# Sharing the score-block expansion into Aexp between the scalar engine and GpSimd, with GpSimd's value-spread and state-mask steps reordered around the GY stages

A Trainium2 kernel in raw Bass, reviewed for correctness before it was run.

## The reference

~~~python
import numpy as np
import jax
import jax.numpy as jnp
def _softmax(x, axis=-1):
    return jax.nn.softmax(x, axis=axis)
def _gelu(x):
    return jax.nn.gelu(x, approximate=True)
def _silu(x):
    return jax.nn.silu(x)
def _sigmoid(x):
    return jax.nn.sigmoid(x)
def _layernorm(x, axis=-1, eps=1e-05):
    m = jnp.mean(x, axis=axis, keepdims=True)
    v = jnp.var(x, axis=axis, keepdims=True)
    return (x - m) / jnp.sqrt(v + eps)
def _scatter_add(tgt, idx, src, axis=0):
    return tgt.at[idx].add(src)
def _segment_sum(src, seg, n):
    return jax.ops.segment_sum(src, seg, n)
kernel_name = 'mk_adaln_d1_jaxref_r4_f2e7a4'
def setup_inputs(seed: int=0):
    np.random.seed(seed)
    _w = jnp.asarray
    def _L0_attn_setup():
        import jax, jax.numpy as jnp
        import numpy as np
        B, T, C = (2, 512, 256)
        H = 16
        D = C // H
        HID = C // 4
        FF = 4 * C
        def _rms_norm(x):
            eps = jnp.finfo(x.dtype).eps
            return x * jax.lax.rsqrt(jnp.mean(jnp.square(x), axis=-1, keepdims=True) + eps)
        key = jax.random.key(seed)
        ks = jax.random.split(key, 11)
        s = lambda fan_in: 1.0 / np.sqrt(fan_in)
        inp = {'x': jax.random.normal(ks[0], (B, T, C), jnp.float32), 'Wq': jax.random.uniform(ks[1], (C, C), jnp.float32, -s(C), s(C)), 'Wk': jax.random.uniform(ks[2], (C, C), jnp.float32, -s(C), s(C)), 'Wv': jax.random.uniform(ks[3], (C, C), jnp.float32, -s(C), s(C)), 'Wm1': jax.random.uniform(ks[4], (HID, C), jnp.float32, -s(C), s(C)), 'bm1': jax.random.uniform(ks[5], (HID,), jnp.float32, -s(C), s(C)), 'Wm2': jax.random.uniform(ks[6], (H, HID), jnp.float32, -s(HID), s(HID)), 'bm2': jax.random.uniform(ks[7], (H,), jnp.float32, -s(HID), s(HID)), 'Wproj': jax.random.uniform(ks[8], (C, C), jnp.float32, -s(C), s(C)), 'Wfc': jax.random.uniform(ks[9], (FF, C), jnp.float32, -s(C), s(C)), 'Wcp': jax.random.uniform(ks[10], (C, FF), jnp.float32, -s(FF), s(FF))}
        return inp
    _L0_attn_in = _L0_attn_setup()
    def _L0_ffn_setup():
        import jax, jax.numpy as jnp
        import numpy as np
        D_MODEL = 256
        HIDDEN = 512
        MOE_DIM = 64
        N_EXPERTS = 8
        TOP_K = 2
        EXP_HIDDEN = HIDDEN // 2
        B, S = (4, 512)
        key = jax.random.key(seed)
        ks = jax.random.split(key, 20)
        def w(k, shape, fan_in):
            return (jax.random.normal(k, shape, dtype=jnp.float32) / np.sqrt(fan_in)).astype(jnp.float32)
        return {'inputs_embeds': jax.random.normal(ks[0], (B, S, D_MODEL), dtype=jnp.float32), 'enc_w': w(ks[1], (D_MODEL, HIDDEN), D_MODEL), 'enc_b': jnp.zeros((HIDDEN,), jnp.float32), 's2c_w': w(ks[2], (HIDDEN, MOE_DIM), HIDDEN), 's2c_b': jnp.zeros((MOE_DIM,), jnp.float32), 'r_w1': w(ks[3], (MOE_DIM, 64), MOE_DIM), 'r_b1': jnp.zeros((64,), jnp.float32), 'r_w2': w(ks[4], (64, N_EXPERTS), 64), 'r_b2': jnp.zeros((N_EXPERTS,), jnp.float32), 'e_w1': w(ks[5], (N_EXPERTS, MOE_DIM, EXP_HIDDEN), MOE_DIM), 'e_b1': jnp.zeros((N_EXPERTS, EXP_HIDDEN), jnp.float32), 'e_w2': w(ks[6], (N_EXPERTS, EXP_HIDDEN, MOE_DIM), EXP_HIDDEN), 'e_b2': jnp.zeros((N_EXPERTS, MOE_DIM), jnp.float32), 'c2s_w': w(ks[7], (MOE_DIM, HIDDEN), MOE_DIM), 'c2s_b': jnp.zeros((HIDDEN,), jnp.float32), 'dec_w': w(ks[8], (HIDDEN, D_MODEL), HIDDEN), 'dec_b': jnp.zeros((D_MODEL,), jnp.float32), 'ln_g': jnp.ones((D_MODEL,), jnp.float32), 'ln_b': jnp.zeros((D_MODEL,), jnp.float32)}
    _L0_ffn_in = _L0_ffn_setup()
    _L0_c = _w((lambda *s: np.random.randn(*s).astype(np.float32) * 0.05)(2, 256))
    _L0_wmod = _w((lambda *s: np.random.randn(*s).astype(np.float32) * 0.05)(256, 6 * 256) * 256 ** (-0.5))
    _d = {'L0_attn_x': _L0_attn_in['x'], 'L0_attn_Wq': _L0_attn_in['Wq'], 'L0_attn_Wk': _L0_attn_in['Wk'], 'L0_attn_Wv': _L0_attn_in['Wv'], 'L0_attn_Wm1': _L0_attn_in['Wm1'], 'L0_attn_bm1': _L0_attn_in['bm1'], 'L0_attn_Wm2': _L0_attn_in['Wm2'], 'L0_attn_bm2': _L0_attn_in['bm2'], 'L0_attn_Wproj': _L0_attn_in['Wproj'], 'L0_attn_Wfc': _L0_attn_in['Wfc'], 'L0_attn_Wcp': _L0_attn_in['Wcp'], 'L0_ffn_enc_w': _L0_ffn_in['enc_w'], 'L0_ffn_enc_b': _L0_ffn_in['enc_b'], 'L0_ffn_s2c_w': _L0_ffn_in['s2c_w'], 'L0_ffn_s2c_b': _L0_ffn_in['s2c_b'], 'L0_ffn_r_w1': _L0_ffn_in['r_w1'], 'L0_ffn_r_b1': _L0_ffn_in['r_b1'], 'L0_ffn_r_w2': _L0_ffn_in['r_w2'], 'L0_ffn_r_b2': _L0_ffn_in['r_b2'], 'L0_ffn_e_w1': _L0_ffn_in['e_w1'], 'L0_ffn_e_b1': _L0_ffn_in['e_b1'], 'L0_ffn_e_w2': _L0_ffn_in['e_w2'], 'L0_ffn_e_b2': _L0_ffn_in['e_b2'], 'L0_ffn_c2s_w': _L0_ffn_in['c2s_w'], 'L0_ffn_c2s_b': _L0_ffn_in['c2s_b'], 'L0_ffn_dec_w': _L0_ffn_in['dec_w'], 'L0_ffn_dec_b': _L0_ffn_in['dec_b'], 'L0_ffn_ln_g': _L0_ffn_in['ln_g'], 'L0_ffn_ln_b': _L0_ffn_in['ln_b'], 'L0_c': _L0_c, 'L0_wmod': _L0_wmod}
    _x0 = _d['L0_attn_x']
    _d['L0_attn_x'] = jax.random.normal(jax.random.fold_in(jax.random.key(seed), 1), (2, 2048, 256), dtype=_x0.dtype)
    del _x0
    return _d
def reference(L0_attn_x, L0_attn_Wq, L0_attn_Wk, L0_attn_Wv, L0_attn_Wm1, L0_attn_bm1, L0_attn_Wm2, L0_attn_bm2, L0_attn_Wproj, L0_attn_Wfc, L0_attn_Wcp, L0_ffn_enc_w, L0_ffn_enc_b, L0_ffn_s2c_w, L0_ffn_s2c_b, L0_ffn_r_w1, L0_ffn_r_b1, L0_ffn_r_w2, L0_ffn_r_b2, L0_ffn_e_w1, L0_ffn_e_b1, L0_ffn_e_w2, L0_ffn_e_b2, L0_ffn_c2s_w, L0_ffn_c2s_b, L0_ffn_dec_w, L0_ffn_dec_b, L0_ffn_ln_g, L0_ffn_ln_b, L0_c, L0_wmod):
    def _L0_attn_ref(x, Wq, Wk, Wv, Wm1, bm1, Wm2, bm2, Wproj, Wfc, Wcp):
        import jax, jax.numpy as jnp
        import numpy as np
        B, T, C = (2, 512, 256)
        H = 16
        D = C // H
        HID = C // 4
        FF = 4 * C
        def _rms_norm(x):
            eps = jnp.finfo(x.dtype).eps
            return x * jax.lax.rsqrt(jnp.mean(jnp.square(x), axis=-1, keepdims=True) + eps)
        b, t, c = x.shape
        h = Wm2.shape[0]
        d = c // h
        q = (x @ Wq.T).reshape(b, t, h, d)
        k = (x @ Wk.T).reshape(b, t, h, d)
        v = (x @ Wv.T).reshape(b, t, h, d)
        surprise = jax.nn.sigmoid(jnp.maximum(x @ Wm1.T + bm1, 0.0) @ Wm2.T + bm2)
        decay = 1.0 - surprise
        qT = jnp.transpose(q, (1, 0, 2, 3))
        kT = jnp.transpose(k, (1, 0, 2, 3))
        vT = jnp.transpose(v, (1, 0, 2, 3))
        dT = jnp.transpose(decay, (1, 0, 2))
        gT = jnp.transpose(surprise, (1, 0, 2))
        def step(state, inp):
            qt, kt, vt, dt, gt = inp
            state = state * dt[..., None, None] + gt[..., None, None] * (kt[..., :, None] * vt[..., None, :])
            yt = jnp.einsum('bhd,bhde->bhe', qt, state)
            return (state, yt)
        state0 = jnp.zeros((b, h, d, d), x.dtype)
        _, ys = jax.lax.scan(step, state0, (qT, kT, vT, dT, gT))
        y = jnp.transpose(ys, (1, 0, 2, 3)).reshape(b, t, c)
        y = y @ Wproj.T
        yn = _rms_norm(y)
        mlp = jnp.square(jnp.maximum(yn @ Wfc.T, 0.0)) @ Wcp.T
        return y + mlp
    def _L0_ffn_ref(inputs_embeds, enc_w, enc_b, s2c_w, s2c_b, r_w1, r_b1, r_w2, r_b2, e_w1, e_b1, e_w2, e_b2, c2s_w, c2s_b, dec_w, dec_b, ln_g, ln_b):
        import jax, jax.numpy as jnp
        import numpy as np
        D_MODEL = 256
        HIDDEN = 512
        MOE_DIM = 64
        N_EXPERTS = 8
        TOP_K = 2
        EXP_HIDDEN = HIDDEN // 2
        B, S = (4, 512)
        b, s, _ = inputs_embeds.shape
        spikes = jax.nn.sigmoid(inputs_embeds @ enc_w + enc_b)
        cont = spikes.reshape(b * s, -1) @ s2c_w + s2c_b
        rh = jax.nn.relu(cont @ r_w1 + r_b1)
        probs = jax.nn.softmax(rh @ r_w2 + r_b2, axis=-1)
        topw, topi = jax.lax.top_k(probs, TOP_K)
        topw = topw / jnp.sum(topw, axis=-1, keepdims=True)
        comb = jnp.sum(jax.nn.one_hot(topi, N_EXPERTS, dtype=cont.dtype) * topw[..., None], axis=1)
        eh = jax.nn.relu(jnp.einsum('nd,edh->neh', cont, e_w1) + e_b1)
        eo = jnp.einsum('neh,ehd->ned', eh, e_w2) + e_b2
        moe_out = jnp.einsum('ned,ne->nd', eo, comb)
        rates = jax.nn.sigmoid(moe_out @ c2s_w + c2s_b)
        x = rates.reshape(b, s, -1)
        dec = jax.nn.sigmoid(x @ dec_w + dec_b)
        mu = jnp.mean(dec, axis=-1, keepdims=True)
        var = jnp.var(dec, axis=-1, keepdims=True)
        return (dec - mu) * jax.lax.rsqrt(var + 1e-05) * ln_g + ln_b
    x = L0_attn_x
    mod = (_silu(L0_c) @ L0_wmod).reshape(L0_c.shape[0], 6, 1, -1)
    sa, ca, ga, sb, cb, gb = (mod[:, 0], mod[:, 1], mod[:, 2], mod[:, 3], mod[:, 4], mod[:, 5])
    ga = (2 * (ga >= 0) - 1) * jnp.maximum(jnp.abs(ga), 0.25)
    gb = (2 * (gb >= 0) - 1) * jnp.maximum(jnp.abs(gb), 0.25)
    h = _layernorm(x, axis=-1) * (1 + ca) + sa
    x = x + ga * _L0_attn_ref(h, L0_attn_Wq, L0_attn_Wk, L0_attn_Wv, L0_attn_Wm1, L0_attn_bm1, L0_attn_Wm2, L0_attn_bm2, L0_attn_Wproj, L0_attn_Wfc, L0_attn_Wcp)
    h = _layernorm(x, axis=-1) * (1 + cb) + sb
    x = x + gb * _L0_ffn_ref(h, L0_ffn_enc_w, L0_ffn_enc_b, L0_ffn_s2c_w, L0_ffn_s2c_b, L0_ffn_r_w1, L0_ffn_r_b1, L0_ffn_r_w2, L0_ffn_r_b2, L0_ffn_e_w1, L0_ffn_e_b1, L0_ffn_e_w2, L0_ffn_e_b2, L0_ffn_c2s_w, L0_ffn_c2s_b, L0_ffn_dec_w, L0_ffn_dec_b, L0_ffn_ln_g, L0_ffn_ln_b)
    return x
_drawn_inputs = setup_inputs
def setup_inputs(seed=0):
    import zlib
    import numpy as np
    out = dict(_drawn_inputs(seed))
    spreads = {'L0_ffn_enc_b': (0.0, 2.0),
     'L0_ffn_s2c_b': (0.0, 0.8),
     'L0_ffn_r_b1': (0.0, 0.8),
     'L0_ffn_r_b2': (0.0, 0.477),
     'L0_ffn_e_b1': (0.0, 0.8),
     'L0_ffn_e_b2': (0.0, 0.8),
     'L0_ffn_c2s_b': (0.0, 0.596),
     'L0_ffn_dec_b': (0.0, 0.1),
     'L0_ffn_ln_g': (1.0, 0.2),
     'L0_ffn_ln_b': (0.0, 0.348)}
    factors = {'L0_attn_Wm1': 5.522,
     'L0_attn_bm1': 33.545,
     'L0_attn_Wm2': 4.699,
     'L0_attn_bm2': 31.8,
     'L0_ffn_enc_w': 4.534,
     'L0_ffn_r_w1': 3.443}
    for name, (base, spread) in spreads.items():
        noise = np.random.default_rng([zlib.crc32(name.encode()), seed]).standard_normal(out[name].shape)
        drawn = base * np.exp(spread * noise) if base else spread * noise
        out[name] = jnp.asarray(drawn.astype(out[name].dtype))
    for name, factor in factors.items():
        out[name] = (out[name] * factor).astype(out[name].dtype)
    return out
~~~

## The kernel before

This version passed the check below.

Parts that the change does not touch are left out, as marked.

~~~python
import numpy as np
import concourse.bass as bass
from concourse import mybir
from contextlib import ExitStack
BATCH, SEQ, C = 2, 2048, 256
HEADS, HD = 16, 16
HID = 64
FF = 1024
ENC = 512
MOE = 64
NE = 8
EH = 256
P = 128
BLK = 512
NBLK = BATCH * SEQ // BLK
NT = BLK // P
CH = 32
NC = BLK // CH
CT = P // CH
LN_EPS = 1e-5
RMS_EPS = float(np.finfo(np.float32).eps)
WEIGHTS = [
# ... lines 23 to 26 left out
]
SPLIT = [("wcp", 128, 8 * C), ("dec", 128, 4 * C), ("ew2", 128, 2 * NE * MOE), ("s2c", 128, 4 * MOE),
         ("c2s", 65, ENC), ("eb2", 16, MOE)]
ATTN_SPLIT = [("wq", 128, 2 * C), ("wkv", 128, 2 * 2 * C), ("wm1", 128, 2 * HID)]
CONSTS = [
    ("ident", 128, 128), ("headblk", 128, 8), ("later", 128, 128), ("eye32", 128, CH), ("pair", 128, 2),
    ("selP", 16, 2 * 128), ("tie", 128, NE * NE), ("inchunk", 16, CH),
    ("neghalf", 128, NT), ("chunk", 128, CT), ("expert", 16, NE),
]
SETUP = [("wmod", 128, 2 * 6 * C), ("lng", 128, C), ("lnb", 128, C), ("cT", 128, 2 * BATCH)]
def offsets(table):
    out, at = {}, 0
    for name, parts, cols in table:
        out[name] = (at, parts, cols)
        at += cols
    return out, at
WOFF, WCOLS = offsets(WEIGHTS)
COFF, CCOLS = offsets(CONSTS)
SOFF, SCOLS = offsets(SETUP)
VOFF, VCOLS = offsets(SPLIT)
AOFF, ACOLS = offsets(ATTN_SPLIT)
G_PE = ["xT0", "xT1", "m1", "q0", "q1", "kv0", "kv1", "kv2", "kv3", "zf", "zt", "kT0", "kT1", "P0", "P1",
        "dk0", "dk1", "dk2", "dk3", "scores", "U0", "U1", "Y0", "Y1", "Y2", "Y3",
        "proj0", "proj1", "y2a", "y2b"]
G_ACT = ["hT0", "xh0", "hT1", "xh1", "m1s", "q0", "q1", "gf", "gt", "kT0", "kT1", "Vm0", "Vm1", "Ae0", "Vm2", "Vm3", "Ae1", "Ae2", "Ae3", "yT0", "yT1",
         "y2T0", "y2T1", "y2a", "y2b", "sq"]
G_DVE = ["stats", "mv", "xn", "xl0", "xl1", "kv0", "kv1", "kv2", "kv3", "df", "dt", "d0", "d1", "P", "pend", "qP",
         "D0", "D1", "D2", "D3", "A0", "A1", "A2", "A3"] \
    + [f"S{c}" for c in range(2 * NC)]
G_POOL = ["var", "rstd", "Qx", "B0", "B1", "B2", "B3", "G0", "G1", "G2", "G3", "Ks0", "Ks1", "Ks2", "Ks3",
          "Vx0", "Sm0", "Vx1", "Sm1", "Vx2", "Sm2", "Sm3", "Vx3"]
F_PE = ["fc0", "fc1"] + [s for m in range(6) for s in (f"fc{m + 2}", f"cp{m}")] + ["cp6", "cp7", "hT0", "hT1"] \
    + [f"enc{m}" for m in range(4)] + ["s2c", "r1", "r2", "cT"] \
    + [s for e in range(NE) for s in [f"e1_{2 * e}", f"e1_{2 * e + 1}", f"sp{e}"]
       + ([f"e2_{2 * e - 2}", f"e2_{2 * e - 1}"] if e else [])] \
    + ["e2_14", "e2_15", "moe"] + [f"c2s{m}" for m in range(4)] + [f"dec{i}" for i in range(4)]
F_ACT = [s for m in range(8) for s in (f"relu{m}", f"sqh{m}")] + ["hT0", "hT1"] \
    + [s for m in range(4) for s in (f"enc{m}", f"ench{m}")] + ["cont", "c1a", "c1b", "rh", "w1", "cT"] \
    + [s for e in range(NE) for s in (f"eh{2 * e}", f"eh{2 * e + 1}", f"ehh{2 * e}", f"ehh{2 * e + 1}")] + ["mT"] + [s for m in range(4) for s in (f"ra{m}", f"rah{m}")] \
    + [f"dec{i}" for i in range(4)]
F_DVE = [s for m in range(8) for s in (f"sq{m}", f"sql{m}")] + ["ms", "r2"] + [f"t{i}" for i in range(4)] \
    + ["tg", "x1", "stats", "mv", "xn"] + [f"encl{m}" for m in range(4)] + ["c2"] \
    + ["L", "gt", "eq", "eqm", "rank4", "rank", "top1", "top2", "l1", "l2m", "l2", "diff",
       "w2", "cw1", "cw2", "comb", "chi", "clo"] \
    + [s for e in range(NE) for s in (f"ew{2 * e}", f"ew{2 * e + 1}", f"ehl{2 * e}", f"ehl{2 * e + 1}")] \
    + ["mTl"] + [f"ral{m}" for m in range(4)] + ["stats3", "mv3"]
F_POOL = ["var", "rstd", "x1b", "var3", "rstd3", "dn", "g3", "out"]
def done(steps, n, name):
    return n * len(steps) + steps.index(name) + 1
def build(nc, x, w_d, c_d, s_d, v_d, a_d, e_d, out):
    f32, f32r = mybir.dt.float32, mybir.dt.float32r
    ALU, ACT, AX = mybir.AluOpType, mybir.ActivationFunctionType, mybir.AxisListType
    ctx = ExitStack()
    with ctx:
        def sb(name, shape):
            return ctx.enter_context(nc.sbuf_tensor(name, shape, f32))
        def sem(name):
            return ctx.enter_context(nc.semaphore(name))
        W = sb("W", [P, WCOLS])
        K = sb("K", [P, CCOLS])
        def w(name):
# ... lines 88 to 135 left out
        BA = sb("BA", [P, NT, HEADS, CH])
        D = sb("D", [P, NT, HEADS, CH])
        S = sb("S", [P, NC, 2, P])
# ... lines 139 to 153 left out
        R = sb("R", [P, 8, BLK])
# ... lines 155 to 166 left out
        L = sb("L", [P, NT, NE])
# ... lines 168 to 184 left out
        pg_all = ctx.enter_context(nc.psum_tensor("pg", [P, 4, BLK], f32))
        pg = [pg_all[:, i, :] for i in range(4)]
        pf = [ctx.enter_context(nc.psum_tensor(f"pf{i}", [P, BLK], f32)) for i in range(4)]
# ... lines 188 to 197 left out
        PIECES = [(v_d[:, 0:1024], h2T[:, :, :].rearrange(flat), W_hi[:, 0:1024], W_lo[:, 0:1024], None),
# ... lines 199 to 204 left out
        SPLIT_DONE = 2 * len(PIECES)
# ... lines 206 to 208 left out
        MOD = (0, 1, 2, 3, 6, 7, 8, 9)
        SETUP_MOD, SETUP_DVE = 7, 31
# ... lines 211 to 217 left out
        ORDER = ["F1", "G0a", "G0b", "F2", "G1", "F3a", "F3b", "G2", "F4", "G3", "F5", "G5", "G6a", "F6", "G6b", "F7",
# ... lines 219 to 233 left out
        carried = [0]
        def carry_wait(eng):
            if eng is nc.tensor:
                nc.tensor.ldweights(K[:, 0:64].bitcast(mybir.dt.bfloat16), tile_position=(0, 0))
# ... lines 238 to 284 left out
        def _(pe):
# ... lines 286 to 315 left out
            def emit(part, n, b):
                if part == "G1":
                    pe.wait_ge(g_dve, done(G_DVE, n, "xn"))
                    before(n, g_act, G_ACT, "y2b")
                    for h in range(2):
# ... lines 321 to 323 left out
                if part == "G2":
                    pe.wait_ge(g_dve, done(G_DVE, n, "xl1"))
                    for kk in range(2):
                        last = thrice(pg[2][0:HID, :], wm1[0][:, kk, :], wm1[1][:, kk, :], xh[kk], xl[kk], kk == 0, kk == 1)
# ... lines 328 to 341 left out
                if part == "G3":
                    pe.wait_ge(g_dve, done(G_DVE, n, "kv1"))
                    carry_wait(nc.tensor)
                    mm(pg[1][0:HEADS, :], w("wm2")[0:HID, :], m1s[0:HID, :], start=True, stop=True).then_inc(g_pe, 1)
                    for i in range(NT):
                        last = mm(pg[2][:, i * HEADS:(i + 1) * HEADS], m1s[:, i * P:(i + 1) * P], w("wm2"),
                                  start=True, stop=True)
                    last.then_inc(g_pe, 1)
                    pe.wait_ge(g_dve, done(G_DVE, n, "kv3"))
                    for h, bank in ((0, 3), (1, 0)):
                        for i in range(NT):
                            last = tr(pg[bank][:, i * P:(i + 1) * P], kv[:, i, h * P:(h + 1) * P])
                        last.then_inc(g_pe, 1)
                if part == "G5":
                    pe.wait_ge(g_dve, done(G_DVE, n, "P"))
                    pe.wait_ge(g_act, done(G_ACT, n, "gt"))
                    for h in range(2):
                        mm(pg[1 + h][:, :], selP[h], Pf[:, :], start=True, stop=True).then_inc(g_pe, 1)
                if part in ("G6a", "G6b"):
                    pe.wait_ge(g_act, done(G_ACT, n, "kT1"))
                    for i, bank in ((0, 3), (1, 0)) if part == "G6a" else ((2, 1), (3, 2)):
                        pe.wait_ge(g_pool, done(G_POOL, n, f"B{i}"))
                        if i == 2:
                            pe.wait_ge(g_dve, done(G_DVE, n, "qP"))
                        mm(pg[bank][:, :], k("later"), BA[:, i, :, :].rearrange("p h t -> p (h t)"),
                           start=True, stop=True).then_inc(g_pe, 1)
# ... lines 368 to 374 left out
                if part in ("G7a", "G7b", "G7c", "G7d"):
                    if part == "G7a":
                        pe.wait_ge(g_pool, done(G_POOL, n, "Qx"))
                        pe.wait_ge(g_dve, done(G_DVE, n, "D3"))
                        carry_wait(nc.tensor)
                    for ih in {"G7a": (0,), "G7b": (1, 2, 3, 4, 5), "G7c": (6,), "G7d": (7,)}[part]:
                        i, h = ih // 2, ih % 2
                        for c in range(CT):
                            t0 = i * P + c * CH
                            for r in range(4):
                                last = mm(pg[r][c * CH:(c + 1) * CH, i * P + h * 64:i * P + h * 64 + 64],
                                          kT[32 * r:32 * r + 32, h, t0:t0 + CH],
                                          Qx[32 * r:32 * r + 32, h, :, t0:t0 + CH], start=True, stop=True)
                    if part == "G7d":
                        last.then_inc(g_pe, 1)
                if part in ("G8", "G9"):
                    u = int(part == "G9")
                    pe.wait_ge(g_pool, done(G_POOL, n, f"Ks{2 * u + 1}"))
                    pe.wait_ge(g_dve, done(G_DVE, n, f"S{NC - 1}" if u else "A3"))
                    for ii in range(2):
                        i = 2 * u + ii
                        pe.wait_ge(g_act, done(G_ACT, n, f"Vm{i}"))
                        for h in range(2):
                            last = mm(pg[2 * ii + h][:, :], Ks[:, i, h * P:(h + 1) * P], Vm[ii][:, :, h * P:(h + 1) * P],
                                      start=True, stop=True)
                    last.then_inc(g_pe, 1)
                if part[0:2] == "GY":
                    i = int(part[2])
                    if i == 0:
                        pe.wait_ge(g_dve, done(G_DVE, n, f"S{2 * NC - 1}"))
                    pe.wait_ge(g_pool, done(G_POOL, n, ("Sm0", "Sm1", "Sm2", "Vx3")[i]))
                    pe.wait_ge(g_act, done(G_ACT, n, f"Ae{i}"))
                    for h in range(2):
                        for c in range(CT):
                            t0 = i * P + c * CH
                            mm(pg[h][:, t0:t0 + CH], S[:, i * CT + c, h, :], qs[:, h, t0:t0 + CH],
                               start=(c == 0), stop=False, skip_group_check=True)
                        for a in range(8 * h, 8 * h + 8):
                            last = mm(pg[h][:, i * P:(i + 1) * P], Vx[:, h, (a % 8) * P:(a % 8 + 1) * P], Aexp[:, a, :],
                                      start=False, stop=(a == 8 * h + 7), skip_group_check=True)
                    last.then_inc(g_pe, 1)
                if part == "G13":
                    pe.wait_ge(g_act, done(G_ACT, n, "yT1"))
                    for h in range(2):
                        for kk in range(2):
                            last = mm(pg[2 + h][:, :], wproj[:, kk, h * P:(h + 1) * P], hT[:, kk, :],
                                      start=(kk == 0), stop=(kk == 1))
                        last.then_inc(g_pe, 1)
                if part == "G14":
                    pe.wait_ge(g_act, done(G_ACT, n, "y2T1"))
                    for i in range(NT):
                        for h in range(2):
                            last = tr(pg[i // 2][:, (i % 2) * C + h * P:(i % 2) * C + (h + 1) * P],
                                      y2T[:, h, i * P:(i + 1) * P])
                        if i % 2:
                            last.then_inc(g_pe, 1)
                if part in ("F1", "F2"):
                    if part == "F1":
                        if first(n):
                            pe.wait_ge(ffn_loaded, 16)
                            pe.wait_ge(setup_dve, SETUP_DVE)
                            pe.wait_ge(split_done, SPLIT_DONE)
                        pe.wait_ge(g_act, done(G_ACT, n, "y2T1"))
                    for m in (range(4) if part == "F1" else range(4, 8)):
                        if m >= 2:
                            pe.wait_ge(f_act, done(F_ACT, n, f"relu{m - 2}"))
                        else:
                            before(n, f_act, F_ACT, f"dec{m}")
                        for kk in range(2):
# ... lines 444 to 470 left out
                if part == "F7":
                    pe.wait_ge(f_act, done(F_ACT, n, "cont"))
                    carry_wait(nc.tensor)
                    mm(pf[3][0:65, :], w("rw1"), cont[0:64, :], start=True, stop=True).then_inc(f_pe, 1)
                if part == "F8":
# ... lines 476 to 522 left out
                               True, True).then_inc(f_pe, 1)
                if part == "F21":
                    for i in range(NT):
                        for kk in range(4):
                            if i == 0:
                                pe.wait_ge(f_dve, done(F_DVE, n, f"ral{kk}"))
                            t_ = slice(i * P, (i + 1) * P)
                            thrice(pf[(1 + i) % 4][:, 0:C], Rr(kk)[:, t_], Rr(4 + kk)[:, t_], wdec[0][:, kk, :],
                                   wdec[1][:, kk, :], kk == 0, False)
                        mm(pf[(1 + i) % 4][:, 0:C], ones, decb[0], start=False, stop=False, skip_group_check=True)
                        mm(pf[(1 + i) % 4][:, 0:C], ones, decb[1], start=False, stop=True,
                           skip_group_check=True).then_inc(f_pe, 1)
            steps(pe, emit)
        @block.scalar
        def _(act):
            A = nc.scalar.activation
            act.wait_ge(mod_loaded, 32)
            A(silu, cTs, ACT.Sigmoid).then_inc(setup_act, 1)
            act.wait_ge(const_loaded, 16)
            act.wait_ge(gla_loaded, 16)
            act.wait_ge(setup_dve, SETUP_MOD)
            def before(n, sem_, table, name):
                if not first(n):
                    act.wait_ge(sem_, done(table, n - 1, name))
            def mask_v(n, i):
                for c in range(CT):
                    last = A(Vm[i % 2][:, c, :], kv[:, i, C:2 * C], ACT.Copy, scale=k("chunk")[:, c:c + 1])
                last.then_inc(g_act, 1)
            def expand(n, i):
                act.wait_ge(g_dve, done(G_DVE, n, f"A{i}"))
                for c in range(CT):
                    last = A(Aexp[:, :, c * CH:(c + 1) * CH], BA[:, i, :, :], ACT.Copy, scale=k("chunk")[:, c:c + 1])
                last.then_inc(g_act, 1)
            def emit(part, n, b):
                if part == "G1":
                    before(n, g_act, G_ACT, "Vm3")
                    before(n, g_pool, G_POOL, "Vx3")
                    if not first(n):
                        act.wait_ge(f_pe, done(F_PE, n - 1, "cp5"))
                    for h in range(2):
                        act.wait_ge(g_pe, done(G_PE, n, f"xT{h}"))
                        A(xfull[:, h, :], pg[h][:, :], ACT.Identity, scale=modT[:, 2 + h, b:b + 1],
                          bias=modT[:, h, b:b + 1]).then_inc(g_act, 1)
                        act.wait_ge(g_act, done(G_ACT, n, f"hT{h}"))
                        A(xh[h], xfull[:, h, :], ACT.Copy).then_inc(g_act, 1)
                if part == "G2":
                    act.wait_ge(g_pe, done(G_PE, n, "m1"))
                    A(m1s[0:HID, :], pg[2][0:HID, :], ACT.Relu, bias=w("bm1")).then_inc(g_act, 1)
                    for h, bank in ((0, 3), (1, 0)):
                        act.wait_ge(g_pe, done(G_PE, n, f"q{h}"))
                        A(qs[:, h, :], pg[bank][:, :], ACT.Copy).then_inc(g_act, 1)
                if part == "G3":
                    act.wait_ge(g_pe, done(G_PE, n, "zf"))
                    A(gf[:, :], pg[1][0:HEADS, :], ACT.Sigmoid, bias=w("bm2")).then_inc(g_act, 1)
                    act.wait_ge(g_pe, done(G_PE, n, "zt"))
                    A(gt[:, :, :].rearrange("p i h -> p (i h)"), pg[2][:, 0:NT * HEADS], ACT.Sigmoid).then_inc(g_act, 1)
                    for h, bank in ((0, 3), (1, 0)):
                        act.wait_ge(g_pe, done(G_PE, n, f"kT{h}"))
                        A(kT[:, h, :], pg[bank][:, :], ACT.Copy).then_inc(g_act, 1)
                if part == "G5":
                    act.wait_ge(g_dve, done(G_DVE, n, "kv3"))
                    act.wait_ge(g_pe, done(G_PE, n, "P1"))
                    mask_v(n, 0)
                    mask_v(n, 1)
                if part == "G8":
                    act.wait_ge(g_dve, done(G_DVE, n, "A3"))
                    act.wait_ge(g_pool, done(G_POOL, n, "Ks3"))
                    expand(n, 0)
                    act.wait_ge(g_pe, done(G_PE, n, "U0"))
                    mask_v(n, 2)
                    mask_v(n, 3)
                if part in ("GY0", "GY1", "GY2"):
                    act.wait_ge(g_pe, done(G_PE, n, f"Y{part[2]}"))
                    expand(n, int(part[2]) + 1)
                if part == "GY3":
                    act.wait_ge(g_pe, done(G_PE, n, "Y3"))
                    for h in range(2):
                        A(hT[:, h, :], pg[h][:, :], ACT.Copy).then_inc(g_act, 1)
                if part == "G13":
# ... lines 602 to 604 left out
                    for h in range(2):
                        act.wait_ge(g_pe, done(G_PE, n, f"proj{h}"))
                        A(y2T[:, h, :], pg[2 + h][:, :], ACT.Copy).then_inc(g_act, 1)
                if part == "G14":
                    before(n, f_dve, F_DVE, "t3")
                    for a in range(2):
                        act.wait_ge(g_pe, done(G_PE, n, f"y2{'ab'[a]}"))
                        A(y2[:, 2 * a:2 * a + 2, :].rearrange("p i c -> p (i c)"), pg[a][:, :], ACT.Copy).then_inc(g_act, 1)
                    act.wait_ge(g_act, done(G_ACT, n, "y2b"))
                    before(n, f_dve, F_DVE, "ms")
                    act.wait_ge(g_pe, done(G_PE, n, "proj1"))
                    for i in range(NT):
                        last = A(hT[:, i // 2, (i % 2) * C:(i % 2 + 1) * C], y2[:, i, :], ACT.Square,
# ... lines 618 to 692 left out
        def _(dve):
            V = nc.vector
# ... lines 695 to 736 left out
            def mine(table, n, name):
                dve.wait_ge(g_dve if table is G_DVE else f_dve, done(table, n, name))
            def emit(part, n, b):
                if part == "G0a":
# ... lines 741 to 743 left out
                    last.then_inc(g_dve, 1)
                    dve.wait_ge(g_dve, done(G_DVE, n, "stats"))
                    carry_wait(nc.vector)
                    for i in range(NT):
                        last = V.bn_aggr(mv[:, i, :], stat[:, i, :])
                    last.then_inc(g_dve, 1)
                if part == "G0b":
                    mine(G_DVE, n, "mv")
                    dve.wait_ge(g_pool, done(G_POOL, n, "rstd"))
                    before(n, g_pe, G_PE, "scores")
                    for i in range(NT):
# ... lines 755 to 763 left out
                if part == "G2":
                    for i, bank in enumerate((1, 2, 3, 0)):
                        dve.wait_ge(g_pe, done(G_PE, n, f"kv{i}"))
                        V.tensor_copy(kv[:, i, :], pg[bank][:, :]).then_inc(g_dve, 1)
                if part == "G3":
                    dve.wait_ge(g_act, done(G_ACT, n, "gf"))
                    V.tensor_scalar(df[:, :], gf[:, :], -1.0, 1.0, ALU.mult, ALU.add).then_inc(g_dve, 1)
                    dve.wait_ge(g_act, done(G_ACT, n, "gt"))
                    V.tensor_scalar(dt[:, :, :].rearrange("p i h -> p (i h)"), gt[:, :, :].rearrange("p i h -> p (i h)"),
                                    -1.0, 1.0, ALU.mult, ALU.add).then_inc(g_dve, 1)
                    mine(G_DVE, n, "df")
                    V.tensor_tensor(pm[:, 0, :].rearrange("p (c t) -> p c t", t=CH), df[:, :].rearrange("p (c t) -> p c t", t=CH),
                                    k("inchunk").unsqueeze(1).to_broadcast([HEADS, NC, CH]), ALU.mult).then_inc(g_dve, 1)
                    mine(G_DVE, n, "d0")
                    V.tensor_tensor(pm[:, 1, :], df[:, :], pm[:, 0, :], ALU.subtract).then_inc(g_dve, 1)
                    mine(G_DVE, n, "d1")
                    V.tensor_tensor_scan(Pf[:, :], pm[:, 0, :], pm[:, 1, :], 0.0, ALU.mult, ALU.add).then_inc(g_dve, 1)
                if part == "G5":
                    dve.wait_ge(g_pe, done(G_PE, n, "P1"))
                    for h in range(2):
                        last = V.tensor_copy(pend[:, h, :], pg[1 + h][:, CH - 1:BLK:CH])
                    last.then_inc(g_dve, 1)
                    dve.wait_ge(g_pool, done(G_POOL, n, "Qx"))
                    for h in range(2):
                        last = V.tensor_tensor(qs[:, h, :], qs[:, h, :], pg[1 + h][:, :], ALU.mult)
                    last.then_inc(g_dve, 1)
                if part in ("G6a", "G6b"):
                    for i, bank in ((0, 3), (1, 0)) if part == "G6a" else ((2, 1), (3, 2)):
                        dve.wait_ge(g_pe, done(G_PE, n, f"dk{i}"))
                        dve.wait_ge(g_pool, done(G_POOL, n, f"G{i}"))
                        d = D[:, i, :, :].rearrange("p h t -> p (h t)")
                        V.tensor_tensor_scan(d, pg[bank][:, :], d, 0.0, ALU.mult, ALU.add).then_inc(g_dve, 1)
                if part == "G7d":
                    dve.wait_ge(g_pe, done(G_PE, n, "scores"))
                    mine(G_DVE, n, "D3")
                    for i in range(NT):
# ... lines 800 to 803 left out
                if part in ("G8b", "G8c", "G9b", "G9c"):
                    u = ("G8b", "G8c", "G9b", "G9c").index(part)
                    dve.wait_ge(g_pe, done(G_PE, n, f"U{u // 2}"))
                    if u == 2:
                        dve.wait_ge(g_pool, done(G_POOL, n, "Sm0"))
                    for c in range(CT * u, CT * (u + 1)):
                        ii, cc = (c // CT) % 2, c % CT
                        for h in range(2):
# ... lines 812 to 815 left out
                            V.scalar_tensor_tensor(dst, src, pend[:, h, c:c + 1], pg[2 * ii + h][:, cc * P:(cc + 1) * P],
                                                   ALU.mult, ALU.add).then_inc(g_dve, 1)
                if part == "GY0" and first(n):
                    for i, (src, buf, hi, lo, _) in enumerate(PIECES):
# ... lines 820 to 839 left out
                if part == "F3b":
                    V.tensor_scalar(ms[:, :], sumsq[:, :], 1.0 / C, RMS_EPS, ALU.mult, ALU.add).then_inc(f_dve, 1)
                    mine(F_DVE, n, "ms")
                    V.reciprocal(r2[:, :], ms[:, :]).then_inc(f_dve, 1)
                    mine(F_DVE, n, "r2")
                if part == "F3b":
                    if not first(n):
                        dve.wait_ge(stored, n * 16)
                    for i in range(NT):
                        dve.wait_ge(f_pe, done(F_PE, n, "cp7"))
                        V.scalar_tensor_tensor(x1[:, i, :], pf[(3, 0)[i // 2]][:, (i % 2) * C:(i % 2 + 1) * C], r2[:, i:i + 1], y2[:, i, :],
                                               ALU.mult, ALU.add).then_inc(f_dve, 1)
                    mine(F_DVE, n, "t3")
                    V.tensor_tensor(x1[:, :, :], x1[:, :, :], ga[b][:, :].unsqueeze(1).to_broadcast([P, NT, C]), ALU.mult).then_inc(f_dve, 1)
                    mine(F_DVE, n, "tg")
                    V.tensor_tensor(x1[:, :, :], x1[:, :, :], xin[b][:, :, :], ALU.add).then_inc(f_dve, 1)
                    mine(F_DVE, n, "x1")
                    for i in range(NT):
                        last = V.bn_stats(stat2[:, i, :], x1[:, i, :])
                    last.then_inc(f_dve, 1)
                    dve.wait_ge(f_dve, done(F_DVE, n, "stats"))
                    carry_wait(nc.vector)
                    for i in range(NT):
                        last = V.bn_aggr(mv2[:, i, :], stat2[:, i, :])
# ... lines 864 to 878 left out
                if part == "F8":
# ... lines 880 to 889 left out
                    mine(F_DVE, n, "eqm")
                    V.tensor_tensor(cmp[:, 0], cmp[:, 0], cmp[:, 1], ALU.add).then_inc(f_dve, 1)
                    mine(F_DVE, n, "rank4")
                    V.tensor_reduce(rank[:, :, :], cmp[:, 0], AX.X, ALU.add).then_inc(f_dve, 1)
                    mine(F_DVE, n, "rank")
                    for a in range(2):
# ... lines 896 to 899 left out
                    mine(F_DVE, n, "l2m")
                    V.tensor_reduce(sc[:, 1, :], lm[:, :, :], AX.X, ALU.add).then_inc(f_dve, 1)
                    mine(F_DVE, n, "l2")
                    V.tensor_tensor(sc[:, 2, :], sc[:, 0, :], sc[:, 1, :], ALU.subtract).then_inc(f_dve, 1)
                    dve.wait_ge(f_act, done(F_ACT, n, "w1"))
                    V.tensor_scalar(sc[:, 4, :], sc[:, 3, :], -1.0, 1.0, ALU.mult, ALU.add).then_inc(f_dve, 1)
                    mine(F_DVE, n, "w2")
                    V.tensor_tensor(lm[:, :, :], top[:, 0, :, :], sc[:, 3, :].unsqueeze(2).to_broadcast([P, NT, NE]), ALU.mult).then_inc(f_dve, 1)
                    V.tensor_tensor(comb[:, :, :], top[:, 1, :, :], sc[:, 4, :].unsqueeze(2).to_broadcast([P, NT, NE]), ALU.mult).then_inc(f_dve, 1)
                    mine(F_DVE, n, "cw2")
                    V.tensor_tensor(comb[:, :, :], comb[:, :, :], lm[:, :, :], ALU.add).then_inc(f_dve, 1)
                    mine(F_DVE, n, "comb")
                    V.tensor_copy(parts16[:, :, 0, :].bitcast(f32r), comb[:, :, :]).then_inc(f_dve, 1)
# ... lines 913 to 934 left out
                if part == "F21":
# ... lines 936 to 939 left out
                    dve.wait_ge(f_dve, done(F_DVE, n, "stats3"))
                    carry_wait(nc.vector)
                    for i in range(NT):
                        last = V.bn_aggr(mv2[:, i, :], stat2[:, i, :])
                    last.then_inc(f_dve, 1)
                    if last_block(n):
# ... lines 946 to 951 left out
                        for a in range(2):
# ... lines 953 to 955 left out
                            dve.wait_ge(end_dve, 2 * a + 2)
                            V.tensor_tensor(res[:, t_, :], dec[:, t_, :], x1[:, t_, :], ALU.add).then_inc(end_dve, 1)
            steps(dve, emit)
        @block.gpsimd
        def _(pool):
            G = nc.gpsimd
            G.memset(Vx[:, :, :].rearrange("p a b -> p (a b)"), 0.0).then_inc(zeroed, 1)
            pool.wait_ge(zeroed, 1)
            pool.wait_ge(const_loaded, 16)
            def before(n, sem_, table, name):
                if not first(n):
                    pool.wait_ge(sem_, done(table, n - 1, name))
            def rsqrt(mv_, out_, eps, table, sem_, n, a):
                G.tensor_scalar(out_[:, :], mv_[:, :, 1], eps, None, ALU.add).then_inc(sem_, 1)
                pool.wait_ge(sem_, done(table, n, a))
                G.tensor_tensor(out_[:, :], out_[:, :], k("neghalf"), ALU.pow).then_inc(sem_, 1)
            def spread_v(n, i):
                if i:
                    pool.wait_ge(g_pe, done(G_PE, n, f"Y{i - 1}"))
                else:
                    before(n, g_pe, G_PE, "Y3")
                carry_wait(nc.gpsimd)
                G.tensor_scalar(vx_diag, kv[:, i, C:2 * C].rearrange("p (a h d) -> p a h d", a=2, h=8), 1.0, 0.0,
                                ALU.mult, ALU.add).then_inc(g_pool, 1)
            def emit(part, n, b):
                if part == "G0a":
                    pool.wait_ge(g_dve, done(G_DVE, n, "mv"))
                    carry_wait(nc.gpsimd)
                    rsqrt(mv, rstd, LN_EPS, G_POOL, g_pool, n, "var")
                if part == "G3":
                    pool.wait_ge(g_act, done(G_ACT, n, "q1"))
                    carry_wait(nc.gpsimd)
                    for h in range(2):
                        for a in range(2):
                            last = G.tensor_scalar(Qx[:, h, a, :], qs[:, h, :], k("pair")[:, a:a + 1], 0.0, ALU.mult, ALU.add)
                    last.then_inc(g_pool, 1)
                    full = [P, HEADS, CH]
                    eye = k("eye32").unsqueeze(1).to_broadcast(full)
                    pool.wait_ge(g_dve, done(G_DVE, n, "dt"))
                    before(n, g_act, G_ACT, "Ae3")
                    for i in range(NT):
                        G.tensor_tensor(BA[:, i, :, :], eye, dt[:, i, :].unsqueeze(2).to_broadcast(full), ALU.mult).then_inc(g_pool, 1)
                    before(n, g_pe, G_PE, "Y3")
                    for i in range(NT):
                        G.tensor_tensor(D[:, i, :, :], eye, gt[:, i, :].unsqueeze(2).to_broadcast(full), ALU.mult).then_inc(g_pool, 1)
                if part == "G6b":
                    before(n, f_dve, F_DVE, "t3")
                    for i in range(NT):
                        pool.wait_ge(g_dve, done(G_DVE, n, f"D{i}"))
                        full = [P, HEADS, HD]
                        G.tensor_tensor(Ks[:, i, :].rearrange("p (h d) -> p h d", h=HEADS),
                                        kv[:, i, 0:C].rearrange("p (h d) -> p h d", h=HEADS),
                                        D[:, i, :, CH - 1:CH].to_broadcast(full), ALU.mult).then_inc(g_pool, 1)
                def keep_blocks(i):
                    def keep(out_, v):
                        blk = k("headblk").unsqueeze(1).unsqueeze(3).to_broadcast([P, v.shape[1], 8, HD])
                        return G.tensor_tensor(out_.rearrange("p c (h d) -> p c h d", h=8), v.rearrange("p c (h d) -> p c h d", h=8),
                                               blk, ALU.mult)
                    lo = i * CT
                    if i == 0:
                        lo = 1
                        keep(S[:, 0, :, :], carry[b][:, :, :])
                    pool.wait_ge(g_dve, done(G_DVE, n, f"S{2 * CT * i + 2 * CT - 1}"))
                    v = S[:, lo:(i + 1) * CT, :, :].rearrange("p c h m -> p (c h) m")
                    keep(v, v).then_inc(g_pool, 1)
                if part == "G8":
                    spread_v(n, 0)
                if part == "G9":
                    keep_blocks(0)
                if part == "GY0":
                    spread_v(n, 1)
                    keep_blocks(1)
                if part == "GY1":
                    spread_v(n, 2)
                    keep_blocks(2)
                    keep_blocks(3)
                if part == "GY2":
                    spread_v(n, 3)
                if part == "F3b":
                    pool.wait_ge(f_dve, done(F_DVE, n, "mv"))
                    carry_wait(nc.gpsimd)
                    rsqrt(mv2, rstd2, LN_EPS, F_POOL, f_pool, n, "var")
                if part == "F5":
                    if first(n):
                        pool.wait_ge(setup_dve, SETUP_DVE)
                    pool.wait_ge(f_dve, done(F_DVE, n, "xn"))
                    G.tensor_tensor(x1[:, :, :], x1[:, :, :], gshift[b][:, :].unsqueeze(1).to_broadcast([P, NT, C]),
                                    ALU.add).then_inc(f_pool, 1)
                if part == "F21":
                    pool.wait_ge(f_dve, done(F_DVE, n, "mv3"))
                    carry_wait(nc.gpsimd)
                    rsqrt(mv2, rstd2, LN_EPS, F_POOL, f_pool, n, "var3")
                    if last_block(n):
                        return
                    pool.wait_ge(f_pool, done(F_POOL, n, "rstd3"))
                    carry_wait(nc.gpsimd)
                    for i in range(NT):
                        last = G.tensor_scalar(dec[:, i, :], dec[:, i, :], mv2[:, i, 0:1], rstd2[:, i:i + 1],
                                               ALU.subtract, ALU.mult)
                    last.then_inc(f_pool, 1)
                    pool.wait_ge(f_pool, done(F_POOL, n, "dn"))
                    G.tensor_tensor(dec[:, :, :], dec[:, :, :], gscale[b][:, :].unsqueeze(1).to_broadcast([P, NT, C]),
                                    ALU.mult).then_inc(f_pool, 1)
                    pool.wait_ge(f_pool, done(F_POOL, n, "g3"))
                    G.tensor_tensor(res[:, :, :], dec[:, :, :], x1[:, :, :], ALU.add).then_inc(f_pool, 1)
            steps(pool, emit)
def pack(table, offs, cols, arrays):
    out = np.zeros((P, cols), np.float32)
# ... lines 1064 to 1066 left out
def kernel(**inputs):
# ... lines 1068 to 1110 left out
    args = [nc.dram_tensor(n, v.shape, mybir.dt.float32, kind="ExternalInput").ap() for n, v in arrays.items()]
    out = nc.dram_tensor("out", (BATCH, SEQ, C), mybir.dt.float32, kind="ExternalOutput").ap()
# ... lines 1113 to 1116 left out
~~~

## The change

Expanding each 128-token score tile into the block-diagonal `Aexp` took four scalar-engine copies per tile, on the path between successive `GY` output matmuls. The change leaves chunks 0 and 1 on the scalar engine and has GpSimd write chunks 2 and 3 with a `tensor_scalar` by the same `chunk` mask. GpSimd's other work is reordered so that state masking is done earlier: `Sm1` moves to `G9c`, and `Sm2` moves one stage ahead. The step table `G_POOL` and the tensor engine's waits are updated to match.

~~~diff
--- before.py
+++ after.py
@@ -53,9 +53,9 @@
 G_DVE = ["stats", "mv", "xn", "xl0", "xl1", "kv0", "kv1", "kv2", "kv3", "df", "dt", "d0", "d1", "P", "pend", "qP",
          "D0", "D1", "D2", "D3", "A0", "A1", "A2", "A3"] \
     + [f"S{c}" for c in range(2 * NC)]
 G_POOL = ["var", "rstd", "Qx", "B0", "B1", "B2", "B3", "G0", "G1", "G2", "G3", "Ks0", "Ks1", "Ks2", "Ks3",
-          "Vx0", "Sm0", "Vx1", "Sm1", "Vx2", "Sm2", "Sm3", "Vx3"]
+          "Vx0", "Aq0", "Sm0", "Sm1", "Aq1", "Vx1", "Sm2", "Aq2", "Vx2", "Sm3", "Aq3", "Vx3"]
 F_PE = ["fc0", "fc1"] + [s for m in range(6) for s in (f"fc{m + 2}", f"cp{m}")] + ["cp6", "cp7", "hT0", "hT1"] \
     + [f"enc{m}" for m in range(4)] + ["s2c", "r1", "r2", "cT"] \
     + [s for e in range(NE) for s in [f"e1_{2 * e}", f"e1_{2 * e + 1}", f"sp{e}"]
        + ([f"e2_{2 * e - 2}", f"e2_{2 * e - 1}"] if e else [])] \
@@ -401,9 +401,9 @@
                 if part[0:2] == "GY":
                     i = int(part[2])
                     if i == 0:
                         pe.wait_ge(g_dve, done(G_DVE, n, f"S{2 * NC - 1}"))
-                    pe.wait_ge(g_pool, done(G_POOL, n, ("Sm0", "Sm1", "Sm2", "Vx3")[i]))
+                    pe.wait_ge(g_pool, done(G_POOL, n, ("Sm0", "Sm2", "Sm3", "Vx3")[i]))
                     pe.wait_ge(g_act, done(G_ACT, n, f"Ae{i}"))
                     for h in range(2):
                         for c in range(CT):
                             t0 = i * P + c * CH
@@ -549,9 +549,9 @@
                     last = A(Vm[i % 2][:, c, :], kv[:, i, C:2 * C], ACT.Copy, scale=k("chunk")[:, c:c + 1])
                 last.then_inc(g_act, 1)
             def expand(n, i):
                 act.wait_ge(g_dve, done(G_DVE, n, f"A{i}"))
-                for c in range(CT):
+                for c in range(CT // 2):
                     last = A(Aexp[:, :, c * CH:(c + 1) * CH], BA[:, i, :, :], ACT.Copy, scale=k("chunk")[:, c:c + 1])
                 last.then_inc(g_act, 1)
             def emit(part, n, b):
                 if part == "G1":
@@ -1017,21 +1017,30 @@
                         keep(S[:, 0, :, :], carry[b][:, :, :])
                     pool.wait_ge(g_dve, done(G_DVE, n, f"S{2 * CT * i + 2 * CT - 1}"))
                     v = S[:, lo:(i + 1) * CT, :, :].rearrange("p c h m -> p (c h) m")
                     keep(v, v).then_inc(g_pool, 1)
+                def expand(i):
+                    pool.wait_ge(g_dve, done(G_DVE, n, f"A{i}" if i else "A3"))
+                    if i:
+                        pool.wait_ge(g_pe, done(G_PE, n, f"Y{i - 1}"))
+                    carry_wait(nc.gpsimd)
+                    for c in range(CT // 2, CT):
+                        last = G.tensor_scalar(Aexp[:, :, c * CH:(c + 1) * CH], BA[:, i, :, :], k("chunk")[:, c:c + 1], 0.0,
+                                               ALU.mult, ALU.add)
+                    last.then_inc(g_pool, 1)
                 if part == "G8":
                     spread_v(n, 0)
+                    expand(0)
                 if part == "G9":
                     keep_blocks(0)
-                if part == "GY0":
-                    spread_v(n, 1)
+                if part == "G9c":
                     keep_blocks(1)
-                if part == "GY1":
-                    spread_v(n, 2)
-                    keep_blocks(2)
-                    keep_blocks(3)
-                if part == "GY2":
-                    spread_v(n, 3)
+                if part in ("GY0", "GY1", "GY2"):
+                    i = int(part[2]) + 1
+                    expand(i)
+                    spread_v(n, i)
+                    if i < 3:
+                        keep_blocks(i + 1)
                 if part == "F3b":
                     pool.wait_ge(f_dve, done(F_DVE, n, "mv"))
                     carry_wait(nc.gpsimd)
                     rsqrt(mv2, rstd2, LN_EPS, F_POOL, f_pool, n, "var")
~~~

## The check

The check is the build for the chip, then a run in the instruction-level simulator with its race detector on. The run must end, and the outputs must be finite and agree with the reference within bounds. The ways it can end:

A. it passes
B. a data race: two accesses to the same memory (SBUF, PSUM or DRAM) that nothing orders, a PSUM bank conflict among them
C. a semaphore race: a wait that different increments can meet, or an increment or clear that is not ordered with a wait and can change what the wait sees
D. deadlock or hang: instructions wait on each other for ever, whether the build finds the cycle, the simulator stops, or the run times out
E. NaN or inf turns up in an output or on the way
F. wrong values: finite, but they differ from the reference by more than the check allows
G. a read of memory that was never written or still holds another tile's data, or an access out of bounds
H. the build refuses the kernel: no space, an operand or instruction that the hardware rules do not allow, or a check of the builder such as low-precision accumulation
I. the chip stops the program with an error

## The review, before the run

**Step table against emission.** GpSimd emits these steps per block:
- G8: Vx0, Aq0
- G9: Sm0
- G9c: Sm1
- GY0: Aq1, Vx1, Sm2
- GY1: Aq2, Vx2, Sm3
- GY2: Aq3, Vx3

This is exactly the new tail of `G_POOL`, with one increment per name. The table grows from 23 to 27 steps, and every visible wait uses `done(G_POOL, ...)`, so targets rescale. `Vx3` is still last, so the ACT wait `before(n, g_pool, G_POOL, "Vx3")` keeps its meaning.

**Reads of Aexp, Vx and S by the tensor engine.** The waits are `("Sm0", "Sm2", "Sm3", "Vx3")[i]`.
- GY0: Sm0 follows Vx0 and Aq0.
- GY1: Sm2 follows Sm1, Aq1 and Vx1.
- GY2: Sm3 follows Sm2, Aq2 and Vx2.
- GY3: Vx3 follows Sm3 and Aq3.

The ACT half is covered by `Ae{i}`. Chunks 0–1 and 2–3 fill all 128 columns, so nothing unwritten or stale is read.

**Overwriting Aexp.** For i > 0, GpSimd waits for `Y{i - 1}`. For i = 0, `spread_v(n, 0)` has already waited for the previous block's Y3. ACT keeps its own Y waits. ACT and GpSimd write disjoint 64-column halves of each head, which is safe if the detector compares exact bytes.

**BA.** GpSimd reads `BA[:, i]` after DVE's A step. B0–B3 of the next block overwrite it after waiting for `Ae3` and that block's `q1`. `q1` follows ACT's wait for Vx3, so Aq3 has finished.

**State masking.** Each `keep_blocks(i)` still waits for `S{8i+7}`.
- Sm1 waits for S15, produced in G8c. That scan step has read S[7], so masking S[4..7] in place is safe.
- Sm2 waits for S23 and Sm3 for S31. Both are implied by Y0, because GY0 waits for S31.
- DVE's wait for Sm0 before G9b still protects `carry`.

**Deadlock.** Aq0 needs A3 from G7d. Sm0 and Sm1 need only G8b and G8c. Aq1 needs Y0, which needs Sm0, Ae0 and S31, and none of these needs Sm1 or Aq1. Y1 needs Sm2, and Y2 needs Sm3. GpSimd reaches each from the preceding Y. No cycle appears, given that G9c precedes GY0 in the partly unseen `ORDER`.

**Operands and numerics.** `Aexp[:, :, c*CH:(c+1)*CH]` and `BA[:, i, :, :]` are both [128, 16, 32]. The form is pointer scalar, 0.0, mult, add, already used for Qx. Everything is in SBUF, as GpSimd requires. Multiplying by the mask and adding zero gives the same values as the scaled copy. No storage is added.

**Least trusted place.** The guards suggest that Aexp reuses D's 2048 columns. ACT waits for `A3` and `Ks3` before `expand(0)`, GpSimd waits for Y3 before rewriting D, and the new code waits for A3 when i is 0.

If so, GpSimd's Ks steps read `D[:, i, :, CH - 1:CH]`, and Aq0 later writes those bytes with no wait on its own Ks3. A3 does not visibly depend on Ks3. The order is program order alone, with Vx0 and the carried wait between.

This is a write after a read on one engine. The Trainium skill's "GPSIMD Engine Reference" says each Q7 core serves its own 16 partitions and starts the next instruction after finishing its share. Both operations are lane-local, so the read precedes the write on every core. The danger that page gives is reading another core's fresh output, which does not occur here. A detector that demands a semaphore even here would report a race.

The body of `carry_wait` for GpSimd is not shown. It gains four calls per block, 32 in all, a small risk.

Chances: A 0.69, B 0.17, C 0.02, D 0.04, E 0.01, F 0.03, G 0.02, H 0.02, I 0.00.

Forecast: A.

## The result

The version failed with a data race.

~~~text
RaceCondition: Single-core race (core 0)
WRITE(D) without proper synchronization with prior op READ(D) which is Pool instruction #23, but this WRITE is only synchronized with Pool instructions through #22.
Prior Instruction I-7768 :  PL TensorTensor wait:S[g_dve]>=17 out=[dt.float32@y2_set:[[1024, 128], [1, 256]]] in=[dt.float32@kv_set:[[2048, 128], [1, 256]], dt.float32@D_set+31:[[2048, 128], [32, 16], [0, 16]]] op=AluOpType.mult  update:S[g_pool]++1
Current Instruction I-7779 :  PL TensorScalarPtr out=[dt.float32@D_set+64:[[2048, 128], [128, 16], [1, 32]]] in=[dt.float32@BA_set:[[2048, 128], [1, 512]], dt.float32@K_set+656:[[666, 128], [1, 1]], 0] op0=AluOpType.mult reverse0=False op1=AluOpType.add reverse1=False apply_transpose=False is_tensor_scalar_addr=False is_scalar_tensor_tensor=False is_tensor_tensor_scan=False negate_second_output=False 
~~~

## The repair

A later version passed the same check. Against the failing version:

~~~diff
--- before.py
+++ after.py
@@ -1016,18 +1016,20 @@
                         lo = 1
                         keep(S[:, 0, :, :], carry[b][:, :, :])
                     pool.wait_ge(g_dve, done(G_DVE, n, f"S{2 * CT * i + 2 * CT - 1}"))
                     v = S[:, lo:(i + 1) * CT, :, :].rearrange("p c h m -> p (c h) m")
                     keep(v, v).then_inc(g_pool, 1)
                 def expand(i):
                     pool.wait_ge(g_dve, done(G_DVE, n, f"A{i}" if i else "A3"))
                     if i:
                         pool.wait_ge(g_pe, done(G_PE, n, f"Y{i - 1}"))
+                    else:
+                        pool.wait_ge(g_pool, done(G_POOL, n, "Ks3"))
                     carry_wait(nc.gpsimd)
                     for c in range(CT // 2, CT):
                         last = G.tensor_scalar(Aexp[:, :, c * CH:(c + 1) * CH], BA[:, i, :, :], k("chunk")[:, c:c + 1], 0.0,
                                                ALU.mult, ALU.add)
                     last.then_inc(g_pool, 1)
                 if part == "G8":
                     spread_v(n, 0)
                     expand(0)
                 if part == "G9":
~~~

## Why

**The two instructions.** The prior instruction waits for `S[g_dve]>=17`. `D0` is the 17th name in `G_DVE`, so with n = 0 this is the Ks0 step of the first block. It reads `D_set+31`, sixteen heads at a step of 32, which is `D[:, 0, :, CH - 1:CH]`.

The current instruction writes `D_set+64` with heads at a step of 128 and runs of 32. That is `Aexp[:, :, 64:96]`, so `Aexp` lies on the memory of `D`. Its mask is at `K_set+656`. `CONSTS` puts `chunk` at column 654, so this is chunk 2. `BA_set` has offset 0, so i = 0. It is the first `G.tensor_scalar` of `expand(0)`, the step Aq0.

**The overlap is real.** Ks0 reads columns 31, 63, 95, 127 and so on up to 511. Within columns 0 to 511 the write covers 64–95, 192–223, 320–351 and 448–479. Columns 95, 223, 351 and 479 are in both.

**What Aq0 had waited for.** For i = 0 the failing version waits only for `"A3"` on `g_dve`. In the first block, `before(n, g_pe, G_PE, "Y3")` in `spread_v` does nothing. A3 follows D3, and DVE waited for `G3` on `g_pool` before that scan, so A3 passes on Pool's progress as far as G3.

The next Pool work instruction in emission order is Ks0. This fits the message: synchronized "through #22", prior read #23. That #22 is G3 is inferred from this order; the numbering itself is not printed. Between Ks0 and Aq0 only Pool's program order remains, and the checker does not accept that.

**How it arose.** In the version before, only ACT wrote `Aexp`, and ACT waits in G8 for both `A3` and `Ks3`. The move gave GpSimd half of that write and took over the `A3` wait, but not `Ks3`.

**The repair.** The only changed lines are `else:` and `pool.wait_ge(g_pool, done(G_POOL, n, "Ks3"))`. In the new table `Ks3` is the 15th name, so the target is 27n + 15. It covers all four Ks reads of `D`, of which the message names only the first.

Aq1 to Aq3 need nothing more. They wait for `Y{i - 1}`, and the tensor engine reaches GY0 only after `Sm0`, which comes after Ks3 in Pool's order. There is no cycle: Ks3, Vx0 and Aq0 stand in that order on Pool, so the wait is for an earlier step.

The wait orders the two accesses by completion, so it is a true ordering and not a way around the check.

**Not involved.** The new step table, the tensor engine's changed waits, the halved ACT loop and the moved `keep_blocks` calls are unchanged in the version that passed. The `"A3"` wait is also unchanged. It orders Aq0 after DVE's steps up to A3 and says nothing of Pool's own later reads.

**Not settled.** One report is shown, in the first block, so nothing is shown of later blocks of the failing version. By the printed code they have the same gap, since `Y3` of the previous block comes before this block's Ks steps. The body of `carry_wait` for GpSimd is not shown; the message shows that it did not supply this ordering.

## On a chip

Harm on the chip is not shown and looks unlikely. The Trainium skill's "GPSIMD Engine Reference" says that each Q7 core serves its own 16 partitions of every instruction and starts the next one when its share is finished; here the read and the write stay in the same partitions, with Vx0 between them. The page does not expressly promise order for a write after a read on one core, and no chip run is shown.

## The review in hindsight

The review found the exact place. It inferred that `Aexp` reuses `D`, and wrote that Aq0 "later writes those bytes with no wait on its own Ks3". It then chose A with 0.69 and gave B 0.17.

The step that went wrong is resting the forecast on "Both operations are lane-local, so the read precedes the write on every core." That is an argument about the chip. The question was what the race detector accepts as order, and the review left that open: "A detector that demands a semaphore even here would report a race."

The code gave a hint. Pool waits on its own earlier work elsewhere: `pool.wait_ge(zeroed, 1)` after its own memset of `Vx`, and `pool.wait_ge(sem_, done(table, n, a))` inside `rsqrt`. These guard writes after writes and reads after writes, so they do not prove the rule for a write after a read, but they show that program order was not relied on there.

The stronger sign was ACT's wait for `Ks3`, which the review itself cited. The old writer of `Aexp` needed that wait, and the new writer did not have it. Working out column 95 would have confirmed the overlap if `Aexp` starts where `D` does; the definition of `Aexp` is not printed.

The other checks, on the step table, the masking order and deadlock, agree with the passing repair, which left those lines alone.

## What to carry to other kernels

When part of a write moves to another engine, list every wait that the old writer had before it and carry each one over, including those on work that the new engine itself did earlier. In this check, program order on GpSimd did not count as order for a write after a read of shared memory; a wait on the engine's own step semaphore did. Where two names may share one buffer, work out the columns of each access, and look at what a wait on another engine passes on: here A3 reached only the Pool work before Ks0.
